# A change to a kernel

A Trainium2 kernel in raw Bass. Each change is traced through the code before it is run; then its result is given, and at the end why.

## The inputs

From the reference program:

~~~python
kernel_name = 'mk_adaln_d1_jaxref_r8_658952'
_drawn_inputs = setup_inputs
def setup_inputs(seed: int=0):
    np.random.seed(seed)
    _w = jnp.asarray
    def _L0_attn_setup():
        import jax, jax.numpy as jnp
        import numpy as np
        D = 128
        key = jax.random.key(seed)
        k0, k1, k2, k3 = jax.random.split(key, 4)
        x = jax.random.normal(k0, (4, 256, D), dtype=jnp.float32)
        Wk = jax.random.normal(k1, (D, D), dtype=jnp.float32) * 0.02
        Wq = jax.random.normal(k2, (D, D), dtype=jnp.float32) * 0.02
        Wv = jax.random.normal(k3, (D, D), dtype=jnp.float32) * 0.02
        return {'x': x, 'Wk': Wk, 'Wq': Wq, 'Wv': Wv}
    _L0_attn_in = _L0_attn_setup()
    def _L0_ffn_setup():
        import jax, jax.numpy as jnp
        import numpy as np
        B, S, H, E, K = (2, 128, 128, 8, 2)
        F = 4 * H
        key = jax.random.key(seed)
        ks = jax.random.split(key, 8)
        std = 0.02
        return {'x': jax.random.normal(ks[0], (B, S, H), jnp.float32), 'gate_w': jax.random.normal(ks[1], (E, H), jnp.float32) * (std / np.sqrt(H)), 'gate_bias': jnp.zeros((E,), jnp.float32), 'Wu': jax.random.normal(ks[2], (E, F, H), jnp.float32) * std, 'bu': jnp.zeros((E, F), jnp.float32), 'Wd': jax.random.normal(ks[3], (E, H, F), jnp.float32) * std, 'bd': jnp.zeros((E, H), jnp.float32), 'sWu': jax.random.normal(ks[4], (F, H), jnp.float32) * std, 'sbu': jnp.zeros((F,), jnp.float32), 'sWd': jax.random.normal(ks[5], (H, F), jnp.float32) * std, 'sbd': jnp.zeros((H,), jnp.float32)}
    _L0_ffn_in = _L0_ffn_setup()
    _L0_c = _w((lambda *s: np.random.randn(*s).astype(np.float32) * 0.05)(2, 128))
    _L0_wmod = _w((lambda *s: np.random.randn(*s).astype(np.float32) * 0.05)(128, 6 * 128) * 128 ** (-0.5))
    _d = {'L0_attn_x': _L0_attn_in['x'], 'L0_attn_Wk': _L0_attn_in['Wk'], 'L0_attn_Wq': _L0_attn_in['Wq'], 'L0_attn_Wv': _L0_attn_in['Wv'], 'L0_ffn_gate_w': _L0_ffn_in['gate_w'], 'L0_ffn_gate_bias': _L0_ffn_in['gate_bias'], 'L0_ffn_Wu': _L0_ffn_in['Wu'], 'L0_ffn_bu': _L0_ffn_in['bu'], 'L0_ffn_Wd': _L0_ffn_in['Wd'], 'L0_ffn_bd': _L0_ffn_in['bd'], 'L0_ffn_sWu': _L0_ffn_in['sWu'], 'L0_ffn_sbu': _L0_ffn_in['sbu'], 'L0_ffn_sWd': _L0_ffn_in['sWd'], 'L0_ffn_sbd': _L0_ffn_in['sbd'], 'L0_c': _L0_c, 'L0_wmod': _L0_wmod}
    _x0 = _d['L0_attn_x']
    _d['L0_attn_x'] = jax.random.normal(jax.random.fold_in(jax.random.key(seed), 1), (2, 2048, 128), dtype=_x0.dtype)
    del _x0
    return _d
def setup_inputs(seed=0):
    import zlib
    import numpy as np
    out = dict(_drawn_inputs(seed))
    spreads = {'L0_ffn_gate_bias': (0.0, 0.352),
     'L0_ffn_bu': (0.0, 0.8),
     'L0_ffn_bd': (0.0, 0.467),
     'L0_ffn_sbu': (0.0, 0.8),
     'L0_ffn_sbd': (0.0, 2.0)}
    factors = {'L0_attn_Wk': 8.0,
     'L0_attn_Wq': 8.0,
     'L0_attn_Wv': 8.0,
     'L0_ffn_gate_w': 5.202,
     'L0_ffn_Wu': 6.016,
     'L0_ffn_Wd': 5.437,
     'L0_ffn_sWu': 8.0,
     'L0_ffn_sWd': 8.0,
     'L0_c': 2.695,
     'L0_wmod': 2.765}
    for name, (base, spread) in spreads.items():
        noise = np.random.default_rng([zlib.crc32(name.encode()), seed]).standard_normal(out[name].shape)
        drawn = base * np.exp(spread * noise) if base else spread * noise
        out[name] = jnp.asarray(drawn.astype(out[name].dtype))
    for name, factor in factors.items():
        out[name] = (out[name] * factor).astype(out[name].dtype)
    return out
~~~

## The kernel

This version passes the check below. Parts that the changes do not touch are left out, as marked.

~~~python
from contextlib import ExitStack
import concourse.bass as bass
from concourse import mybir
ALU = mybir.AluOpType
ACT = mybir.ActivationFunctionType
F32 = mybir.dt.float32
F32R = mybir.dt.float32r
AX_X = mybir.AxisListType.X
P = 128
BLOCK = 512
TPB = BLOCK // P
MASKED = -1.0e30
LN_EPS = 1e-5
PROJECT_AHEAD = 4
def pair_order(batches, pairs):
    return [(b, p) for b in range(batches) for p in range(pairs)]
class Steps:
    def __init__(self, base=0):
        self.base, self.n = base, 0
    def next(self):
        self.n += 1
        return self.base + self.n
def adaln_attention_moe(nc, x, Wk, Wq, Wv, gate_w, gate_bias, Wu, bu, Wd, bd, sWu, sbu, sWd, sbd, c, wmod, out):
    NB, SEQ, D = x.shape
    E, F, _ = Wu.shape
    assert D == P and SEQ % BLOCK == 0 and F % P == 0
    NT = SEQ // P
    NQ = SEQ // BLOCK
    TILES = NB * NT
    FC = F // P
    SLOTS = E + 1
    NBLK = NB * NQ
    SUM_LAG = 3
    SCALE = float(D) ** -0.5
    NPAIR = NT // 2
    PAIR = 2 * P
    ORDER = pair_order(NB, NPAIR)
    TILE = [(b, 2 * p + t) for b, p in ORDER for t in range(2)]
    NTILE = len(TILE)
    assert NTILE == TILES
    def chunks(i):
        return range(TILE[i][1] // TPB + 1)
    def key_tiles(i, k):
        t = TILE[i][1]
        return TPB if k < t // TPB else t % TPB + 1
    CHUNK = [0]
    for i in range(NTILE):
        CHUNK.append(CHUNK[-1] + len(chunks(i)))
    NCH = CHUNK[NTILE]
    TURN_LAG = 1
    EXP_LEAD = 1
    def turned_in(i):
        return i - TURN_LAG if 0 <= i - TURN_LAG < NTILE else None
    def pv_of(i):
        n = i - 2 - TURN_LAG
        return (n // 2, n % 2) if 0 <= n < NTILE else None
    def added_at(r):
        return 2 * r + 4 + TURN_LAG
    def added_in(i):
        n = i - 4 - TURN_LAG
        return n // 2 if n % 2 == 0 and 0 <= n < NTILE else None
    FIRST = [(TILE.index((b, q * TPB)), b, q) for b in range(NB) for q in range(NQ)]
    BLOCKS = [(b, q) for _, b, q in sorted(FIRST)]
    STARTS = []
    for first, b, q in sorted(FIRST, reverse=True):
        STARTS.insert(0, min([first - PROJECT_AHEAD] + [n - 2 for n in STARTS[:1]]))
    STARTS[1] = min(STARTS[1], STARTS[0] + 2)
    NUMBER = {block: n for n, block in enumerate(BLOCKS)}
    LAST_TILE = [TILE.index((b, q * TPB + TPB - 1)) for b, q in BLOCKS]
    QRING = 3
    assert all(LAST_TILE[n - QRING] < STARTS[n] + 1 + QK for n in range(QRING, len(BLOCKS)) for QK in (1,))
    def phase(i, lag):
        return STARTS.index(i - lag) if i - lag in STARTS else None
    FINISH = [(added_at(ORDER.index((b, 2 * q + 1))), b, q) for b in range(NB) for q in range(NQ)]
    DONE = [(b, q) for _, b, q in sorted(FINISH)]
    DONE_AT = [at for at, _, _ in sorted(FINISH)]
    def second(i, lag):
        return DONE_AT.index(i - lag) if i - lag in DONE_AT else None
    FIRST_STEP = STARTS[0] - 3
    STEPS = DONE_AT[-1] + 5
    X_STATS, X_NORM, X_T, X_QK, X_V = -3, -1, 0, 1, 2
    Y_STATS, Y_NORM, Y_T, Y_GATE = 0, 2, 3, 4
    def weights_in(i):
        return {STARTS[0] - 1: 0, WEIGHTS_1: 1}.get(i)
    WEIGHTS_1 = 3
    assert WEIGHTS_1 < STARTS[BLOCKS.index((1, 0))] + X_V
    SHARED_AT = [NTILE + TURN_LAG, DONE_AT[-1], DONE_AT[-1] + Y_NORM, DONE_AT[-1] + Y_T]
    assert DONE == [(b, q) for b in range(NB) for q in range(NQ)]
    Y_BANK = (4, 7)
    RING = 5
    ring = []
    for i in range(FIRST_STEP, STEPS):
        if phase(i, X_QK) is not None:
            ring += [("q", phase(i, X_QK), 0), ("k", phase(i, X_QK), 0)]
        if phase(i, X_V) is not None:
            ring += [("v", phase(i, X_V), 0)]
        if 0 <= i < NTILE:
            ring += [("s", i, k) for k in chunks(i)]
        if weights_in(i) is not None:
            ring += [("w", weights_in(i), j) for j in range(2)]
    SLOT = {item: n for n, item in enumerate(ring)}
    turn = []
    for i in range(FIRST_STEP, STEPS):
        if phase(i, X_T) is not None:
            turn.append(("x", phase(i, X_T), 0))
        if added_in(i) is not None:
            turn.append(("o", added_in(i), 0))
        if second(i, Y_GATE) is not None:
            turn.append(("g", second(i, Y_GATE), 0))
        if second(i, Y_T) is not None:
            turn.append(("y", second(i, Y_T), 0))
        if turned_in(i) is not None:
            turn += [("p", turned_in(i), k) for k in chunks(turned_in(i))]
    TURN = {item: n for n, item in enumerate(turn)}
    def on_act(c):
        return c % 2 == 0
    def act_turns(c):
        return sum(on_act(n) for n in range(c))
    def dve_turns(c):
        return c - act_turns(c)
    ROW_BU, ROW_BD = 0, SLOTS * FC
    ROW_GATE = ROW_BD + SLOTS
    ROWS = ROW_GATE + E
    assert ROWS <= P
    SA, CA, GA, SB, CB, GB = range(6)
    MOD_PART = [slice(0, 2), slice(2, 6)]
    w_dram = nc.dram_tensor("route_scratch", (NB, NT, E, P), F32, kind="Internal").ap()
    with ExitStack() as ctx:
        def sb(name, shape, dt=F32):
            return ctx.enter_context(nc.sbuf_tensor(name, shape, dt))
        def sem(name):
            return ctx.enter_context(nc.semaphore(name))
        bank = [ctx.enter_context(nc.psum_tensor(f"bank{i}", [P, BLOCK], F32)) for i in range(8)]
# ... lines 134 to 150 left out
        EPS, MINUS_HALF, THREE_HALVES = range(3)
# ... lines 152 to 154 left out
        rstd = sb("rstd", [P, 2, TPB])
        xn = sb("xn", [P, 2, BLOCK])
        xn2 = sb("xn2", [P, BLOCK])
        hT = sb("hT", [P, 2, BLOCK])
# ... lines 159 to 171 left out
        row_sum = sb("row_sum", [P, 2])
        row_inv = sb("row_inv", [P, 2])
        oT = sb("oT", [P, 2, PAIR])
        raw = sb("raw", [P, 2, 2, F])
        up_hi = sb("up_hi", [P, 2, F], F32R)
        up_lo = sb("up_lo", [P, 2, F], F32R)
        down_hi = sb("down_hi", [P, 2, FC * P], F32R)
        down_lo = sb("down_lo", [P, 2, FC * P], F32R)
        logits = sb("logits", [P, TILES * E])
        mod_raw = [bank[4][:, 0:6 * NB], bank[7][:, 0:6 * NB]]
        wmod_sb = probs[:, 0, 0:6 * P]
        wqkv = probs[:, 1, 0:3 * P]
        a_sb = probs[:, :, :]
        a_hi = kq_hi[:, 0:2 * FC * BLOCK].rearrange("p (u f) -> p u f", u=2)
        a_lo = kq_lo[:, 0:2 * FC * BLOCK].rearrange("p (u f) -> p u f", u=2)
        raw_up, raw_down = raw[:, 0, :, :], raw[:, 1, :, :]
        v_of = [v_sb[:, :], raw[:, :, :, :].rearrange("p j s f -> p (j s f)")]
        PCH = 2 * SEQ // BLOCK
        probs_at = probs[:, :, :].rearrange("p u (c k) -> p (u c) k", k=BLOCK)
        assert SEQ == FC * BLOCK and NT * PAIR == TILES * P and NB == 2
        acc = probsT[:, 0, :]
        w_bc = probsT[:, 1, :].rearrange("p (b t) -> p b t", b=NB)
        yw = xn
        accg = hT
        work = [v_sb[:, n * TILES * E:(n + 1) * TILES * E] for n in range(7)]
# ... lines 197 to 211 left out
        pool_step = sem("pool_step")
        xn_ready, xT_done = sem("xn_ready"), sem("xT_done")
        h_hi_done, h_lo_done = sem("h_hi_done"), sem("h_lo_done")
        qk_done, v_mm, qk_hi_done, qk_lo_done, v_done = sem("qk_done"), sem("v_mm"), sem("qk_hi_done"), sem("qk_lo_done"), sem("v_done")
# ... lines 216 to 219 left out
        h2_lo_done, gate_done, logit_done = sem("h2_lo_done"), sem("gate_done"), sem("logit_done")
# ... lines 221 to 225 left out
        START = 1
# ... lines 227 to 231 left out
        def tok(tile, n=1):
            return bass.ds(tile * P, n * P)
        def k_cols(n):
            b, q = BLOCKS[n]
            return slice(b * SEQ + q * BLOCK, b * SEQ + (q + 1) * BLOCK)
        def q_cols(n, tile=0, tiles=TPB):
            at = TILES * P + n % QRING * BLOCK + tile * P
            return slice(at, at + tiles * P)
        def mod(j, b):
            return mods[:, j * NB + b:j * NB + b + 1]
        def wmod_part(part):
            return slice(MOD_PART[part].start * P, MOD_PART[part].stop * P)
        block = ctx.enter_context(nc.Block())
        @block.sync
        def _(sync):
            def load_raw(s, up, down):
                sync.dma_start(raw_up[:, s % 2, :].rearrange("p (f h) -> p f h", f=FC),
                               up.rearrange("(f p) h -> p f h", p=P)).then_inc(raw_in[s % 2], 16)
                sync.dma_start(raw_down[:, s % 2, :], down).then_inc(raw_in[s % 2], 16)
            def load_x(n):
                b, q = BLOCKS[n]
                at = slice(q * TPB, (q + 1) * TPB)
                sync.dma_start(x_view[:, b, at, :], x_tiles[:, b, at, :]).then_inc(x_in[n], 16)
            load_x(0)
            load_raw(0, sWu, sWd)
            load_x(1)
            for at, src in ((ROW_BU, sbu.rearrange("(c f) -> c f", f=P)),
                            (ROW_BU + FC, bu.rearrange("e (c f) -> (e c) f", f=P)),
                            (ROW_BD, sbd.rearrange("(o h) -> o h", o=1)),
                            (ROW_BD + 1, bd), (ROW_GATE, gate_w)):
                sync.dma_start(rows[at:at + src.shape[0], :], src).then_inc(rows_in, 16)
            sync.dma_start(wmod_sb[:, wmod_part(1)], wmod[:, wmod_part(1)]).then_inc(wmod_in[1], 16)
            load_x(2)
# ... lines 265 to 275 left out
            def load_weights_bc(s, e, b):
                sync.dma_start(w_bc[:, b, :].rearrange("p (n t) -> p n t", n=NT),
                               w_dram[b, :, e, :].rearrange("n (o t) -> o n t", o=1).broadcast_to([P, NT, P])
                               ).then_inc(w_bc_in[b], 16)
# ... lines 280 to 341 left out
        def _(pe):
            def transpose4(dst, src, n=TPB):
                for t in range(n):
                    last = nc.tensor.transpose(dst[:, t * P:(t + 1) * P], src[:, t * P:(t + 1) * P], ident[:, :])
                return last
            def three(dst, w_hi, w_lo, m_hi, m_lo, start, stop):
                nc.tensor.matmul(dst, w_hi, m_hi, start=start, stop=False)
                nc.tensor.matmul(dst, w_hi, m_lo, start=False, stop=False)
                return nc.tensor.matmul(dst, w_lo, m_hi, start=False, stop=stop)
            def weights_T(s, loads, dst=lambda j: bank[5 + j]):
                pe.wait_ge(raw_in[s % 2], 32 * loads)
                for j, src in ((0, raw_up), (1, raw_down)):
                    transpose4(dst(j), src[:, s % 2, :], FC).then_inc(wT_done, 1)
            def rows_to_columns():
                pe.wait_ge(pool_ready, 6)
                pe.wait_ge(rows_in, 16 * 5)
                nc.tensor.transpose(bank[6][:, 0:ROWS], rows[0:ROWS, :], ident[0:ROWS, 0:ROWS]).then_inc(rows_T, 1)
            def modulation(part):
                pe.wait_ge(silu_ready, 1)
                pe.wait_ge(wmod_in[part], 16)
                for j in range(6)[MOD_PART[part]]:
                    last = nc.tensor.matmul(mod_raw[part][:, j * NB:(j + 1) * NB], wmod_sb[:, j * P:(j + 1) * P],
                                            silu[:, 3, :], start=True, stop=True)
                last.then_inc(mod_mm, 1)
            def wait_turn(item):
                n = TURN[item]
                if n >= 2:
                    kind, i, k = turn[n - 2]
                    if kind == "x":
                        pe.wait_ge(h_hi_done, i + 1)
                    elif kind == "o":
                        pe.wait_ge(x1_done, i + 1)
                    elif kind == "y":
                        pe.wait_ge(h2T_ready, i + 1)
                    elif kind == "g":
                        pe.wait_ge(logit_done, i + 1)
                    elif on_act(CHUNK[i] + k):
                        pe.wait_ge(pT_act, act_turns(CHUNK[i] + k) + 1)
                    else:
                        pe.wait_ge(pT_dve, dve_turns(CHUNK[i] + k) + 1)
                return bank[RING + n % 2]
            def wait_ring(item):
                n = SLOT[item]
                if n >= RING:
                    kind, i, k = ring[n - RING]
                    if kind == "v":
                        pe.wait_ge(v_done, i + 1)
                    elif kind == "s":
                        pe.wait_ge(exp_done, CHUNK[i] + k + 1)
                    elif kind == "w":
                        pe.wait_ge(w_lo_done, 2 * i + k + 1)
                    else:
                        pe.wait_ge(qk_lo_done, 2 * i + (kind == "k") + 1)
                return bank[n % RING]
            def x_T(n):
                pe.wait_ge(xn_ready, n + 1)
                if n == 1:
                    pe.wait_ge(cols_ready, 1)
                transpose4(wait_turn(("x", n, 0)), xn[:, n % 2, :]).then_inc(xT_done, 1)
            def project_qk(n):
                pe.wait_ge(h_lo_done, n + 1)
                if n == 0:
                    pe.wait_ge(consts_r, 3)
                for j in range(2):
                    w = slice(j * P, (j + 1) * P)
                    three(wait_ring(("qk"[j], n, 0))[:, :], wqkv_hi[:, w], wqkv_lo[:, w], hT_hi[:, n % 2, :],
                          hT_lo[:, n % 2, :], True, True).then_inc(qk_done, 1)
            def project_v(n):
                w = slice(2 * P, 3 * P)
                dst = wait_ring(("v", n, 0))
                for t in range(TPB):
                    ts = slice(t * P, (t + 1) * P)
                    last = three(dst[:, ts], hT_hi[:, n % 2, ts], hT_lo[:, n % 2, ts], wqkv_hi[:, w],
                                 wqkv_lo[:, w], True, True)
                last.then_inc(v_mm, 1)
# ... lines 417 to 424 left out
                    k_at = slice(b * SEQ + k * BLOCK, b * SEQ + k * BLOCK + n)
                    nc.tensor.matmul(dst[:, 0:n], kq_hi[:, q_at], kq_hi[:, k_at], start=True, stop=False)
                    if k == t // TPB:
                        nc.tensor.matmul(dst[:, n - P:n], ident_r[:, :], mask_r[:, :], start=False, stop=False)
                    nc.tensor.matmul(dst[:, 0:n], kq_hi[:, q_at], kq_lo[:, k_at], start=False, stop=False)
                    nc.tensor.matmul(dst[:, 0:n], kq_lo[:, q_at], kq_hi[:, k_at], start=False,
                                     stop=True).then_inc(score_done, 1)
            def probs_T(i):
                for k in chunks(i):
                    dst = wait_turn(("p", i, k))
                    pe.wait_ge(exp_done, CHUNK[i] + k + 1)
                    transpose4(dst, probs_at[:, (CHUNK[i] + k) % PCH, :], key_tiles(i, k)).then_inc(pT_done, 1)
            def pv(r, half):
                b, p = ORDER[r]
                if half == 0:
                    pe.wait_ge(v_done, NUMBER[b, p // 2] + 1)
                    if r:
                        pe.wait_ge(oT_ready, r)
                    else:
                        pe.wait_ge(mods_ready, 2)
                    pe.wait_ge(pT_act, act_turns(CHUNK[2 * r + 2]))
                    pe.wait_ge(pT_dve, dve_turns(CHUNK[2 * r + 2]))
                for j in range(half * (p + 1), (half + 1) * (p + 1)):
                    lo = P if j == 2 * p + 1 else 0
                    mm = nc.tensor.matmul(bank[7][:, lo:PAIR], v_of[b][:, j * P:(j + 1) * P],
                                          probsT[:, r % 2, j * PAIR + lo:(j + 1) * PAIR], start=(j == 0),
                                          stop=(j == 2 * p + 1))
                if half:
                    mm.then_inc(pv_done, 1)
            def o_T(r):
                dst = wait_turn(("o", r, 0))
                pe.wait_ge(oT_ready, r + 1)
                transpose4(dst, oT[:, r % 2, :], 2).then_inc(oTT_done, 1)
            def x2_T(n):
                dst = wait_turn(("y", n, 0))
                pe.wait_ge(x2n_ready, n + 1)
                transpose4(dst, xn2[:, :]).then_inc(x2T_done, 1)
            def gate(n):
                dst = wait_turn(("g", n, 0))
                pe.wait_ge(h2T_ready, n + 1)
                for t in range(TPB):
                    last = nc.tensor.matmul(dst[:, t * E:(t + 1) * E], h2T[:, t * P:(t + 1) * P],
                                            cols[:, ROW_GATE:ROW_GATE + E], start=True, stop=True)
                last.then_inc(gate_done, 1)
            def up(s, u, blk, at):
                for f in range(FC):
                    fs = slice(f * P, (f + 1) * P)
                    if not (isinstance(u, int) and u < 1):
                        pe.wait_ge(gelu_done, FC * u - FC + f + 1)
                    three(bank[f][:, :], up_hi[:, s % 2, fs], up_lo[:, s % 2, fs], h2_hi[:, bass.ds(at, BLOCK)],
                          h2_lo[:, bass.ds(at, BLOCK)], True, True).then_inc(up_done, 1)
            def down(s, u, par):
                if not (isinstance(u, int) and u < 2):
                    pe.wait_ge(yw_ready, START + u - 1)
                for f in range(FC):
                    if f % 2 == 0:
                        pe.wait_ge(a_lo_done, 2 * u + f // 2 + 1)
                    fs, at = slice(f * P, (f + 1) * P), slice(f * BLOCK, (f + 1) * BLOCK)
                    mm = three(bank[Y_BANK[par]][:, :], down_hi[:, s % 2, fs], down_lo[:, s % 2, fs],
                               a_hi[:, par, at], a_lo[:, par, at], f == 0, f == FC - 1)
                mm.then_inc(down_done, 1)
# ... lines 486 to 492 left out
                    weights_T(s + 1, loads)
                with pe.Fori(1, NBLK // 2) as it:
                    up(s, base + it * 2, 0, it * (2 * BLOCK))
                    down(s, base + it * 2 - 1, 1)
                    up(s, base + it * 2 + 1, 1, it * (2 * BLOCK) + BLOCK)
                    down(s, base + it * 2, 0)
            def shared_unit(n):
                if n == 0:
                    pe.wait_ge(w_lo_done, 2)
                pe.wait_ge(h2_lo_done, n + 1)
                up(0, n, n % 2, n * BLOCK)
                if n > 0:
                    down(0, n - 1, (n - 1) % 2)
            for i in range(FIRST_STEP, STEPS):
                if i == FIRST_STEP:
                    pe.wait_ge(pool_ready, 6)
                    pe.wait_ge(c_in, 16)
                    nc.tensor.transpose(bank[2][:, 0:NB], c_rows[:, :], ident[0:NB, 0:NB]).then_inc(c_T, 1)
                    modulation(0)
# ... lines 512 to 532 left out
                if weights_in(i) is not None:
                    weights_T(weights_in(i), 1, lambda j: wait_ring(("w", weights_in(i), j)))
                if i in SHARED_AT:
                    shared_unit(SHARED_AT.index(i))
            pe.wait_ge(logit_done, NBLK)
            for n in range(len(SHARED_AT), NBLK):
                shared_unit(n)
                if n == NBLK - 2:
# ... lines 541 to 551 left out
            def sum_T(n):
                pe.wait_ge(accg_ready, n + 1)
                if n >= 2:
                    pe.wait_ge(out_ready, n - 1)
                transpose4(bank[5 + n % 2], accg[:, n % 2, :]).then_inc(accT_done, 1)
            base = (SLOTS - 1) * NBLK
            pe.wait_ge(w_lo_done, 2 * SLOTS)
            for n in range(NBLK):
                up(SLOTS - 1, base + n, n % 2, n * BLOCK)
                down(SLOTS - 1 if n else SLOTS - 2, base + n - 1, (n - 1) % 2)
                if n >= SUM_LAG:
                    sum_T(n - SUM_LAG)
# ... lines 564 to 567 left out
        def _(act):
            act.dma_start(c_rows[:, :], c).then_inc(c_in, 16)
            act.dma_start(wmod_sb[:, wmod_part(0)], wmod[:, wmod_part(0)]).then_inc(wmod_in[0], 16)
            for j, w in enumerate((Wq, Wk, Wv)):
                act.dma_start(wqkv[:, j * P:(j + 1) * P], w).then_inc(qkv_in, 16)
            def weights_hi(s, n_slot, src=lambda j: bank[5 + j]):
                for j, dst in ((0, up_hi), (1, down_hi)):
                    act.wait_ge(wT_done, 2 * n_slot + j + 1)
                    nc.scalar.copy(dst[:, s % 2, :], src(j)[:, :]).then_inc(w_hi_done, 1)
            act.wait_ge(c_T, 1)
            nc.scalar.activation(silu[:, 0, :], bank[2][:, 0:NB], ACT.Exp, scale=-1.0).then_inc(silu_exp, 1)
            def h_hi(n):
                b = BLOCKS[n][0]
                act.wait_ge(xT_done, n + 1)
                if n >= 2:
                    act.wait_ge(h_lo_done, n - 1)
                    act.wait_ge(v_mm, n - 1)
                if n == 0:
                    act.wait_ge(mods_ready, 1)
                src = bank[RING + TURN[("x", n, 0)] % 2]
                nc.scalar.activation(hT[:, n % 2, :], src[:, :], ACT.Identity, bias=mod(SA, b), scale=mod(CA, b))
                nc.scalar.activation(hT_hi[:, n % 2, :], src[:, :], ACT.Identity, bias=mod(SA, b),
                                     scale=mod(CA, b)).then_inc(h_hi_done, 1)
            def qk_high(n):
                act.wait_ge(qk_done, 2 * n + 1)
                if n >= QRING:
                    act.wait_ge(score_done, CHUNK[LAST_TILE[n - QRING] + 1])
                nc.scalar.activation(kq_hi[:, q_cols(n)], bank[SLOT["q", n, 0] % RING][:, :], ACT.Copy,
                                     scale=SCALE).then_inc(qk_hi_done, 1)
                act.wait_ge(qk_done, 2 * n + 2)
                nc.scalar.copy(kq_hi[:, k_cols(n)], bank[SLOT["k", n, 0] % RING][:, :]).then_inc(qk_hi_done, 1)
            def v_out(n):
                b, q = BLOCKS[n]
                act.wait_ge(v_mm, n + 1)
                nc.scalar.copy(v_of[b][:, q * BLOCK:(q + 1) * BLOCK],
                               bank[SLOT["v", n, 0] % RING][:, :]).then_inc(v_done, 1)
            def exps(i, k):
                c = CHUNK[i] + k
                if k == 0:
                    act.wait_ge(neg_max_ready, i + 1)
                if c >= PCH:
                    act.wait_ge(pT_done, c - PCH + 1)
                n = key_tiles(i, k) * P
                nc.scalar.activation(probs_at[:, c % PCH, 0:n], bank[SLOT["s", i, k] % RING][:, 0:n], ACT.Exp,
                                     bias=neg_max[:, i:i + 1],
                                     accum_out=exp_sum[:, i, k:k + 1]).then_inc(exp_done, 1)
            def probs_out(i, k):
                c = CHUNK[i] + k
                act.wait_ge(pT_done, c + 1)
                if i >= 4:
                    act.wait_ge(pv_done, i // 2 - 1)
                n = key_tiles(i, k)
                at = i % 2 * P
                dst = probsT[:, i // 2 % 2, :].rearrange("p (j t) -> p j t", t=PAIR)
                src = bank[RING + TURN["p", i, k] % 2][:, 0:n * P].rearrange("p (j t) -> p j t", t=P)
                nc.scalar.copy(dst[:, TPB * k:TPB * k + n, at:at + P], src).then_inc(pT_act, 1)
            def o_out(r):
                act.wait_ge(pv_done, r + 1)
                if r == 0:
                    act.wait_ge(mods_ready, 2)
                if r >= 2:
                    act.wait_ge(oTT_done, r - 1)
                nc.scalar.activation(oT[:, r % 2, :], bank[7][:, 0:PAIR], ACT.Copy,
                                     scale=mod(GA, ORDER[r][0])).then_inc(oT_ready, 1)
            def h2(n):
                b, q = DONE[n]
                act.wait_ge(x2T_done, n + 1)
                if n >= 1:
                    act.wait_ge(gate_done, n)
                    act.wait_ge(h2_lo_done, n)
                src = bank[RING + TURN["y", n, 0] % 2]
                nc.scalar.activation(h2T[:, :], src[:, :], ACT.Identity, bias=mod(SB, b), scale=mod(CB, b))
                nc.scalar.activation(h2_hi[:, tok(b * NT + q * TPB, TPB)], src[:, :], ACT.Identity,
                                     bias=mod(SB, b), scale=mod(CB, b)).then_inc(h2T_ready, 1)
            def gelus(s, u, par):
                for f in range(FC):
                    act.wait_ge(up_done, FC * u + f + 1)
                    if f % 2 == 0 and not (isinstance(u, int) and u < 2):
                        act.wait_ge(a_lo_done, 2 * u + f // 2 - 3)
                    nc.scalar.activation(a_sb[:, par, f * BLOCK:(f + 1) * BLOCK], bank[f][:, :], ACT.Gelu,
                                         bias=bias_now[:, s % 2, f:f + 1]).then_inc(gelu_done, 1)
            def shared_unit(n):
                if n == 0:
                    act.wait_ge(biases_ready, 1)
                gelus(0, n, n % 2)
                if n >= 2:
                    act.wait_ge(down_done, n - 1)
                act.wait_ge(gelu_done, FC * (n + 1))
                nc.scalar.copy(a_hi[:, n % 2, 2 * BLOCK:4 * BLOCK], a_sb[:, n % 2, 2 * BLOCK:4 * BLOCK]).then_inc(a_hi_act, 1)
            for i in range(FIRST_STEP, STEPS):
# ... lines 658 to 674 left out
                if s is not None:
                    weights_hi(s, s, lambda j: bank[SLOT["w", s, j] % RING])
                if i in SHARED_AT:
                    shared_unit(SHARED_AT.index(i))
            act.wait_ge(logit_done, NBLK)
            nc.scalar.activation(work[0], logits[:, :], ACT.Exp, scale=-1.0).then_inc(sig_exp, 1)
            for n in range(len(SHARED_AT), NBLK):
                shared_unit(n)
            def slot(s, base, n_slot, prefetch):
                act.wait_ge(w_lo_done, 2 * n_slot + 2)
                gelus(s, base, 0)
                gelus(s, base + 1, 1)
                if prefetch:
                    act.wait_ge(down_done, base)
                    weights_hi(s + 1, n_slot + 1)
                with act.Fori(1, NBLK // 2) as it:
                    for par in range(2):
                        gelus(s, base + it * 2 + par, par)
# ... lines 693 to 696 left out
            def scale_sum(n):
                act.wait_ge(acc_done, START + (SLOTS - 2) * NBLK + n + 1)
                if n >= 2:
                    act.wait_ge(accT_done, n - 1)
                nc.scalar.activation(accg[:, n % 2, :], acc[:, n * BLOCK:(n + 1) * BLOCK], ACT.Copy,
                                     scale=mod(GB, n // NQ)).then_inc(accg_ready, 1)
# ... lines 703 to 710 left out
        def _(dve):
            dve.sem_inc(yw_ready, START)
            def weights_lo(s, n_slot, src=lambda j: bank[5 + j]):
                if not isinstance(n_slot, int) or n_slot > 1:
                    nc.vector.tensor_copy(bias_now[:, s % 2, :], cols[:, bass.ds(n_slot * FC + ROW_BU, FC)])
                for j, hi, lo in ((0, up_hi, up_lo), (1, down_hi, down_lo)):
                    dve.wait_ge(w_hi_done, 2 * n_slot + j + 1)
                    nc.vector.tensor_tensor(lo[:, s % 2, :], src(j)[:, :], hi[:, s % 2, :].bitcast(F32),
                                            ALU.subtract).then_inc(w_lo_done, 1)
# ... lines 720 to 723 left out
            def silu_of_c():
                dve.wait_ge(silu_exp, 1)
                nc.vector.tensor_scalar(silu[:, 1, :], silu[:, 0, :], 1.0, None, ALU.add).then_inc(dve_step, 1)
                dve.wait_ge(dve_step, step.next())
                nc.vector.reciprocal(silu[:, 2, :], silu[:, 1, :]).then_inc(dve_step, 1)
                dve.wait_ge(dve_step, step.next())
                nc.vector.tensor_tensor(silu[:, 3, :], silu[:, 2, :], bank[2][:, 0:NB], ALU.mult).then_inc(silu_ready, 1)
            def columns():
                dve.wait_ge(rows_T, 1)
                nc.vector.tensor_copy(cols[:, :], bank[6][:, 0:ROWS]).then_inc(cols_ready, 1)
                dve.wait_ge(cols_ready, 1)
                nc.vector.tensor_copy(bias_now[:, :, :], cols[:, ROW_BU:ROW_BU + 2 * FC].rearrange("p (s f) -> p s f", s=2)
                                      ).then_inc(biases_ready, 1)
            def projection_weights():
                dve.wait_ge(qkv_in, 48)
                nc.vector.tensor_copy(wqkv_hi[:, :], wqkv[:, :]).then_inc(consts_r, 1)
                dve.wait_ge(consts_r, 2)
                nc.vector.tensor_tensor(wqkv_lo[:, :], wqkv[:, :], wqkv_hi[:, :].bitcast(F32), ALU.subtract).then_inc(consts_r, 1)
            def shift_and_scale(src, shift, scale):
                nc.vector.tensor_copy(mods[:, shift * NB:(shift + 1) * NB], src[:, shift * NB:(shift + 1) * NB])
                return nc.vector.tensor_scalar(mods[:, scale * NB:(scale + 1) * NB], src[:, scale * NB:(scale + 1) * NB],
                                               1.0, None, ALU.add)
            def first_mods():
                dve.wait_ge(mod_mm, 1)
                shift_and_scale(mod_raw[0], SA, CA).then_inc(mods_ready, 1)
            def other_mods():
                dve.wait_ge(mod_mm, 2)
                shift_and_scale(mod_raw[1], SB, CB)
                assert (GA, GB) == (2, 5)
                gates, raw_gates = (ap.rearrange("p (g j b) -> p g j b", g=2, b=NB)[:, :, GA, :] for ap in (mods[:, :], mod_raw[1]))
                nc.vector.tensor_scalar(gsign[:, :, :], raw_gates, 0.0, 2.0, ALU.is_ge, ALU.mult).then_inc(dve_step, 1)
                dve.wait_ge(dve_step, step.next())
# ... lines 756 to 761 left out
            def signal(instruction):
                instruction.then_inc(dve_step, 1)
                return step.next()
            turns, pending = [0], {}
            def take_statistics(which, b, q):
                for t in range(TPB):
                    last = nc.vector.bn_stats(stats[:, which, t, :], x_sb[:, tok(b * NT + q * TPB + t)])
                pending["stats", which] = signal(last)
            def take_moments(which):
                dve.wait_ge(dve_step, pending.pop(("stats", which)))
                for t in range(TPB):
                    last = nc.vector.bn_aggr(moments[:, which, t, :], stats[:, which, t, :])
                last.then_inc(moments_ready, 1)
                turns[0] += 1
                pending["rstd", which] = turns[0]
            def normalise(dst, which, b, q):
                dve.wait_ge(rstd_ready, pending.pop(("rstd", which)))
                for t in range(TPB):
                    last = nc.vector.tensor_scalar(dst[:, t * P:(t + 1) * P], x_sb[:, tok(b * NT + q * TPB + t)],
                                                   moments[:, which, t, 0:1], rstd[:, which, t:t + 1],
                                                   ALU.subtract, ALU.mult)
                return last
            def x_statistics(n):
                dve.wait_ge(x_in[n], 16)
                take_statistics(0, *BLOCKS[n])
            def x_norm(n):
                if n >= 2:
                    dve.wait_ge(xT_done, n - 1)
                normalise(xn[:, n % 2, :], 0, *BLOCKS[n]).then_inc(xn_ready, 1)
            def h_low(n):
                dve.wait_ge(h_hi_done, n + 1)
                if n >= 2:
                    dve.wait_ge(v_mm, n - 1)
                nc.vector.tensor_tensor(hT_lo[:, n % 2, :], hT[:, n % 2, :], hT_hi[:, n % 2, :].bitcast(F32),
                                        ALU.subtract).then_inc(h_lo_done, 1)
            def qk_low(n):
                at = q_cols(n)
                dve.wait_ge(qk_hi_done, 2 * n + 1)
                nc.vector.scalar_tensor_tensor(out=kq_lo[:, at], in0=bank[SLOT["q", n, 0] % RING][:, :], scalar=SCALE,
                                               in1=kq_hi[:, at].bitcast(F32), op0=ALU.mult,
                                               op1=ALU.subtract).then_inc(qk_lo_done, 1)
                at = k_cols(n)
                dve.wait_ge(qk_hi_done, 2 * n + 2)
                nc.vector.tensor_tensor(kq_lo[:, at], bank[SLOT["k", n, 0] % RING][:, :],
                                        kq_hi[:, at].bitcast(F32), ALU.subtract).then_inc(qk_lo_done, 1)
            def row_max(i):
                many = len(chunks(i)) > 1
                for k in chunks(i):
                    n = key_tiles(i, k) * P
                    dve.wait_ge(score_done, CHUNK[i] + k + 1)
                    dst = chunk_max[:, i % 2, k:k + 1] if many else neg_max[:, i:i + 1]
                    last = nc.vector.tensor_reduce(dst, bank[SLOT["s", i, k] % RING][:, 0:n], AX_X, ALU.max,
                                                   negate=not many)
                if many:
                    dve.wait_ge(dve_step, signal(last))
                    last = nc.vector.tensor_reduce(neg_max[:, i:i + 1], chunk_max[:, i % 2, 0:len(chunks(i))], AX_X,
                                                   ALU.max, negate=True)
                last.then_inc(neg_max_ready, 1)
            def probs_out(i, k):
                c = CHUNK[i] + k
                dve.wait_ge(pT_done, c + 1)
                if i >= 4:
                    dve.wait_ge(pv_done, i // 2 - 1)
                n = key_tiles(i, k)
                at = i % 2 * P
                dst = probsT[:, i // 2 % 2, :].rearrange("p (j t) -> p j t", t=PAIR)
                src = bank[RING + TURN["p", i, k] % 2][:, 0:n * P].rearrange("p (j t) -> p j t", t=P)
                nc.vector.tensor_copy(dst[:, TPB * k:TPB * k + n, at:at + P], src).then_inc(pT_dve, 1)
            def residual(r):
                b, p = ORDER[r]
                dve.wait_ge(dve_step, pending.pop("inv"))
                dve.wait_ge(oTT_done, r + 1)
                src = bank[RING + TURN["o", r, 0] % 2]
                for t in range(2):
                    at = tok(b * NT + 2 * p + t)
                    last = nc.vector.scalar_tensor_tensor(out=x_sb[:, at], in0=src[:, t * P:(t + 1) * P],
                                                          scalar=row_inv[:, t:t + 1], in1=x_sb[:, at],
                                                          op0=ALU.mult, op1=ALU.add)
                last.then_inc(x1_done, 1)
            def x2_statistics(n):
                b, q = DONE[n]
                dve.wait_ge(x1_done, ORDER.index((b, 2 * q + 1)) + 1)
                take_statistics(1, b, q)
            def x2_norm(n):
                if n >= 1:
                    dve.wait_ge(x2T_done, n)
                normalise(xn2[:, :], 1, *DONE[n]).then_inc(x2n_ready, 1)
            def h2_low(n):
                b, q = DONE[n]
                at = tok(b * NT + q * TPB, TPB)
                dve.wait_ge(h2T_ready, n + 1)
                nc.vector.tensor_tensor(h2_lo[:, at], h2T[:, :], h2_hi[:, at].bitcast(F32),
                                        ALU.subtract).then_inc(h2_lo_done, 1)
            def logits_out(n):
                b, q = DONE[n]
                dve.wait_ge(gate_done, n + 1)
                if n == 0:
                    dve.wait_ge(gate_b_in, 16)
                at = slice((b * NQ + q) * TPB * E, (b * NQ + q + 1) * TPB * E)
                nc.vector.tensor_tensor(logits[:, at].rearrange("p (n e) -> p n e", e=E),
                                        bank[RING + TURN["g", n, 0] % 2][:, 0:TPB * E].rearrange("p (n e) -> p n e", e=E),
                                        gate_b[:, :].rearrange("p (o e) -> p o e", o=1).broadcast_to([P, TPB, E]),
                                        ALU.add).then_inc(logit_done, 1)
            def per_expert(ap):
                return ap.rearrange("p (n o) -> p n o", o=1).broadcast_to([P, TILES, E])
            count = down_count[:, :].rearrange("p (o e) -> p o e", o=1).broadcast_to([P, TILES, E])
            def route_scores():
                dve.wait_ge(sig_exp, 1)
                nc.vector.tensor_scalar(score, score, 1.0, None, ALU.add).then_inc(dve_step, 1)
                dve.wait_ge(dve_step, step.next())
                nc.vector.reciprocal(score, score).then_inc(dve_step, 1)
                dve.wait_ge(dve_step, step.next())
# ... lines 874 to 889 left out
            def route_weights():
# ... lines 891 to 899 left out
                dve.wait_ge(dve_step, step.next())
                for n, pick in enumerate((pick1, pick2)):
                    last = nc.vector.tensor_tensor(pick, pick, per_expert(best[:, n, :]), ALU.mult)
                last.then_inc(dve_step, 1)
# ... lines 904 to 906 left out
            def split(u, par, helped=False):
                for h in range(FC // 2):
# ... lines 909 to 912 left out
                    if helped and h == 1:
                        dve.wait_ge(a_hi_act, u + 1)
                    else:
                        chunk = u + 1 if helped else 2 * u + h + 1 - NBLK
                        nc.vector.tensor_copy(a_hi[:, par, at], a_sb[:, par, at]).then_inc(a_hi_done, 1)
                        dve.wait_ge(a_hi_done, chunk)
                    nc.vector.tensor_tensor(a_lo[:, par, at], a_sb[:, par, at], a_hi[:, par, at].bitcast(F32),
                                            ALU.subtract).then_inc(a_lo_done, 1)
            def weigh(u, par, blk, n_slot, shared):
                dve.wait_ge(down_done, u + 1)
                bias = cols[:, bass.ds(n_slot + ROW_BD, 1)]
                if shared:
                    nc.vector.tensor_scalar(acc[:, bass.ds(blk * BLOCK, BLOCK)], bank[Y_BANK[par]][:, :], bias, 0.1,
                                            ALU.add, ALU.mult).then_inc(yw_ready, 1)
                else:
                    if not (isinstance(u, int) and u < NBLK + 2):
                        dve.wait_ge(acc_done, START + u - NBLK - 1)
                    w = w_bc[:, :, :].rearrange("p b t -> p (b t)")[:, bass.ds(blk * BLOCK, BLOCK)]
                    nc.vector.scalar_tensor_tensor(out=yw[:, par, :], in0=bank[Y_BANK[par]][:, :], scalar=bias, in1=w,
                                                   op0=ALU.add, op1=ALU.mult).then_inc(yw_ready, 1)
# ... lines 933 to 946 left out
            def shared_unit(n):
                split(n, n % 2, True)
                if n > 0:
                    weigh(n - 1, (n - 1) % 2, n - 1, 0, True)
# ... lines 951 to 1013 left out
            def add_sum(n):
                dve.wait_ge(accT_done, n + 1)
                at = slice(n * BLOCK, (n + 1) * BLOCK)
                nc.vector.tensor_tensor(x_sb[:, at], bank[5 + n % 2][:, :], x_sb[:, at], ALU.add).then_inc(out_ready, 1)
# ... lines 1018 to 1028 left out
_INS = ['L0_attn_x', 'L0_attn_Wk', 'L0_attn_Wq', 'L0_attn_Wv', 'L0_ffn_gate_w', 'L0_ffn_gate_bias', 'L0_ffn_Wu',
        'L0_ffn_bu', 'L0_ffn_Wd', 'L0_ffn_bd', 'L0_ffn_sWu', 'L0_ffn_sbu', 'L0_ffn_sWd', 'L0_ffn_sbd', 'L0_c', 'L0_wmod']
def kernel(**inputs):
# ... lines 1032 to 1037 left out
    for name in _INS:
        a = _np.ascontiguousarray(inputs[name])
        arrays[f"in_{name}_dram"] = a
        args.append(nc.dram_tensor(f"in_{name}_dram", a.shape, _mybir.dt.from_np(a.dtype), kind="ExternalInput").ap())
    shape = inputs["L0_attn_x"].shape
    args.append(nc.dram_tensor("out_0_dram", shape, _mybir.dt.float32, kind="ExternalOutput").ap())
# ... lines 1044 to 1047 left out
~~~

## The check

Each version is built for the chip and then run in the instruction-level simulator with its race detector on. The run must end, and the outputs must be finite and agree with the reference within bounds. A version can fail by a data race, a semaphore race, a deadlock, NaN or inf, wrong values, a read of memory that it has not written, or a refusal by the build. The simulator fills memory that was never written with NaN and refuses most reads of bytes that still belong to an earlier tile.

## Change 1, to the kernel above

~~~diff
--- before.py
+++ after.py
@@ -11,7 +11,7 @@
 TPB = BLOCK // P
 MASKED = -1.0e30
 LN_EPS = 1e-5
-PROJECT_AHEAD = 4
+PROJECT_AHEAD = 5
 def pair_order(batches, pairs):
     return [(b, p) for b in range(batches) for p in range(pairs)]
 class Steps:
@@ -87,7 +87,7 @@
     SHARED_AT = [NTILE + TURN_LAG, DONE_AT[-1], DONE_AT[-1] + Y_NORM, DONE_AT[-1] + Y_T]
     assert DONE == [(b, q) for b in range(NB) for q in range(NQ)]
     Y_BANK = (4, 7)
-    RING = 5
+    RING, TURNS = 4, 3
     ring = []
     for i in range(FIRST_STEP, STEPS):
         if phase(i, X_QK) is not None:
@@ -178,7 +178,7 @@
         down_hi = sb("down_hi", [P, 2, FC * P], F32R)
         down_lo = sb("down_lo", [P, 2, FC * P], F32R)
         logits = sb("logits", [P, TILES * E])
-        mod_raw = [bank[4][:, 0:6 * NB], bank[7][:, 0:6 * NB]]
+        mod_raw = [bank[RING - 1][:, 0:6 * NB], bank[7][:, 0:6 * NB]]
         wmod_sb = probs[:, 0, 0:6 * P]
         wqkv = probs[:, 1, 0:3 * P]
         a_sb = probs[:, :, :]
@@ -365,8 +365,8 @@
                 last.then_inc(mod_mm, 1)
             def wait_turn(item):
                 n = TURN[item]
-                if n >= 2:
-                    kind, i, k = turn[n - 2]
+                if n >= TURNS:
+                    kind, i, k = turn[n - TURNS]
                     if kind == "x":
                         pe.wait_ge(h_hi_done, i + 1)
                     elif kind == "o":
@@ -379,7 +379,7 @@
                         pe.wait_ge(pT_act, act_turns(CHUNK[i] + k) + 1)
                     else:
                         pe.wait_ge(pT_dve, dve_turns(CHUNK[i] + k) + 1)
-                return bank[RING + n % 2]
+                return bank[RING + n % TURNS]
             def wait_ring(item):
                 n = SLOT[item]
                 if n >= RING:
@@ -584,7 +584,7 @@
                     act.wait_ge(v_mm, n - 1)
                 if n == 0:
                     act.wait_ge(mods_ready, 1)
-                src = bank[RING + TURN[("x", n, 0)] % 2]
+                src = bank[RING + TURN[("x", n, 0)] % TURNS]
                 nc.scalar.activation(hT[:, n % 2, :], src[:, :], ACT.Identity, bias=mod(SA, b), scale=mod(CA, b))
                 nc.scalar.activation(hT_hi[:, n % 2, :], src[:, :], ACT.Identity, bias=mod(SA, b),
                                      scale=mod(CA, b)).then_inc(h_hi_done, 1)
@@ -619,7 +619,7 @@
                 n = key_tiles(i, k)
                 at = i % 2 * P
                 dst = probsT[:, i // 2 % 2, :].rearrange("p (j t) -> p j t", t=PAIR)
-                src = bank[RING + TURN["p", i, k] % 2][:, 0:n * P].rearrange("p (j t) -> p j t", t=P)
+                src = bank[RING + TURN["p", i, k] % TURNS][:, 0:n * P].rearrange("p (j t) -> p j t", t=P)
                 nc.scalar.copy(dst[:, TPB * k:TPB * k + n, at:at + P], src).then_inc(pT_act, 1)
             def o_out(r):
                 act.wait_ge(pv_done, r + 1)
@@ -635,7 +635,7 @@
                 if n >= 1:
                     act.wait_ge(gate_done, n)
                     act.wait_ge(h2_lo_done, n)
-                src = bank[RING + TURN["y", n, 0] % 2]
+                src = bank[RING + TURN["y", n, 0] % TURNS]
                 nc.scalar.activation(h2T[:, :], src[:, :], ACT.Identity, bias=mod(SB, b), scale=mod(CB, b))
                 nc.scalar.activation(h2_hi[:, tok(b * NT + q * TPB, TPB)], src[:, :], ACT.Identity,
                                      bias=mod(SB, b), scale=mod(CB, b)).then_inc(h2T_ready, 1)
@@ -825,13 +825,13 @@
                 n = key_tiles(i, k)
                 at = i % 2 * P
                 dst = probsT[:, i // 2 % 2, :].rearrange("p (j t) -> p j t", t=PAIR)
-                src = bank[RING + TURN["p", i, k] % 2][:, 0:n * P].rearrange("p (j t) -> p j t", t=P)
+                src = bank[RING + TURN["p", i, k] % TURNS][:, 0:n * P].rearrange("p (j t) -> p j t", t=P)
                 nc.vector.tensor_copy(dst[:, TPB * k:TPB * k + n, at:at + P], src).then_inc(pT_dve, 1)
             def residual(r):
                 b, p = ORDER[r]
                 dve.wait_ge(dve_step, pending.pop("inv"))
                 dve.wait_ge(oTT_done, r + 1)
-                src = bank[RING + TURN["o", r, 0] % 2]
+                src = bank[RING + TURN["o", r, 0] % TURNS]
                 for t in range(2):
                     at = tok(b * NT + 2 * p + t)
                     last = nc.vector.scalar_tensor_tensor(out=x_sb[:, at], in0=src[:, t * P:(t + 1) * P],
@@ -859,7 +859,7 @@
                     dve.wait_ge(gate_b_in, 16)
                 at = slice((b * NQ + q) * TPB * E, (b * NQ + q + 1) * TPB * E)
                 nc.vector.tensor_tensor(logits[:, at].rearrange("p (n e) -> p n e", e=E),
-                                        bank[RING + TURN["g", n, 0] % 2][:, 0:TPB * E].rearrange("p (n e) -> p n e", e=E),
+                                        bank[RING + TURN["g", n, 0] % TURNS][:, 0:TPB * E].rearrange("p (n e) -> p n e", e=E),
                                         gate_b[:, :].rearrange("p (o e) -> p o e", o=1).broadcast_to([P, TPB, E]),
                                         ALU.add).then_inc(logit_done, 1)
             def per_expert(ap):
~~~

### Trace

1. Hunks in order.
 - `PROJECT_AHEAD` 4 to 5: moves `STARTS`, `FIRST_STEP`, and the positions of x, q, k, v and slot-0 weight items.
 - `RING, TURNS = 4, 3`: ring becomes banks 0-3, turn banks become 4, 5, 6 (were 0-4 and 5, 6).
 - `mod_raw[0]`: bank 4 to bank 3.
 - `wait_turn`: distance and modulus 2 to `TURNS`.
 - Readers `h_hi`, `probs_out` (ACT), `h2`, `probs_out` (DVE), `residual`, `logits_out`: modulus 2 to `TURNS`.
 - Unchanged: `Y_BANK = (4, 7)`, `bank[f]` in `up`, `bank[6]` in `rows_to_columns`, `bank[5 + j]`.

2. Schedule. Block first tiles are 0, 4, ..., 28. Subtracting 5 gives -5, -1, 3, 7, 11, 15, 19, 23; `STARTS[1]` becomes min(-1, -3) = -3. `FIRST_STEP` is -8. Asserts: `WEIGHTS_1 < STARTS[4] + X_V` is 3 < 13; the `QRING` one at n = 3 is 3 < 9, at n = 4 it is 7 < 13, at n = 7 it is 19 < 25. They hold.

3. Do all users of the turn bank agree on the modulus? PE returns `bank[RING + n % TURNS]`; each of the six readers uses the same expression with its own item. `wait_turn` looks at `turn[n - TURNS]`, the previous holder of that bank, and waits on its reader's increment (`h_hi_done`, `x1_done`, `h2T_ready`, `logit_done`, `pT_act` or `pT_dve`). Consistent within the ring of turns.

4. Does `mod_raw[0]` in bank 3 collide with the first ring user? Ring items: w(0,0), w(0,1) are slots 0, 1 at step -6; q0, k0 slots 2, 3 at step -4; v0 slot 4; q1, k1 slots 5, 6; v1 slot 7; s(0,0) slot 8. k0 takes bank 3 with no ring wait (3 < 4). `project_qk(0)` has `pe.wait_ge(h_lo_done, n + 1)`; `h_low(0)` waits `h_hi_done`, and `h_hi(0)` has `act.wait_ge(mods_ready, 1)`, which `first_mods` raises after reading bank 3. Ordered by that chain. Bank 2 with `c_T` is covered by it as well: the silu readers precede the modulation.

5. Is `bank[6]` of `rows_to_columns` still guarded? x0 is turn 0 (bank 4), x1 turn 1 (bank 5), and p(0,0) at step 1 is turn 2 (bank 6). `x_T(1)` waits `cols_ready` 1, raised by the DVE copy out of bank 6, and PE reaches p(0,0) afterwards. Closed by `if n == 1: pe.wait_ge(cols_ready, 1)`.

6. Can a four-bank ring block? A tile has at most four chunks, so all its scores fit. s(14,0) waits for exp of s(13,0), which needs tile 13's scores and `pT_done` of an earlier chunk. At step 12, q4 and k4 precede four scores, so s(12,3) waits `qk_lo_done` of k4; the old spacing already made a last chunk wait on q in such a step, and `qk_low` does q and k together. At step 13, v4 precedes four scores, and s(13,3) now waits `v_done` 5. That is harmless if ACT issues `v_out(4)` before `exps(13, 0)`; the ACT step body (lines 658 to 674) is left out, so this stays open and is not counted as a finding.

7. Early ring wait: v0 in bank 0 waits `w_lo_done` 1, reached from `weights_T(0)` at step -6 and `weights_hi`/`weights_lo`. Nothing printed in those depends on v0. No cycle visible.

8. Bank 4 is now a turn bank, while `Y_BANK[0]` is also 4. Do the two uses overlap in time? `DONE_AT` = 2r+5 at r = 1, 3, ..., 15: 7, 11, ..., 31, 35. So `SHARED_AT` = [33, 35, 37, 38]. `shared_unit(1)` at step 35 runs `down(0, 0, 0)`, writing bank 4; `shared_unit(3)` at 38 runs `down(0, 2, 0)`, bank 4 again. Turn items run on until step 39 (g7).

9. Numbering the tail. Turn items: 8 x, 16 o, 8 g, 8 y and 80 p, total 120, numbers 0 to 119. From the end: g7 (step 39) is 119, bank 6; y7 (step 38) is 118, bank 5; in step 35 the list adds o15 then g6, so g6 is 117 and o15 is 116; 117 % 3 = 0, bank 4; o15 is bank 6. y6 (step 34) is 115, bank 5; o14 (step 33) is 114, bank 4. p(31,3) is 113.

10. So in step 35 PE runs `gate(6)` into bank 4 and then, at the printed tail of the same step, `shared_unit(1)`, whose `down(0, 0, 0)` also writes bank 4. The reader of g6 is DVE `logits_out(6)`, which raises `logit_done` to 7. What makes `down(0, 0, 0)` wait for it? `wait_turn` is not called. In `down`, `yw_ready` is skipped for u < 2; the only wait is `pe.wait_ge(a_lo_done, 2 * u + f // 2 + 1)`, values 1 and 2. In `up(0, 1, ...)`: `gelu_done` 1 to 4. In `shared_unit(1)`: `h2_lo_done` 2. `pe.wait_ge(logit_done, NBLK)` comes only after the step loop.

11. Could `a_lo_done` 1 and 2 imply `logits_out(6)`? Those increments are by `split(0, 0, True)` in DVE `shared_unit(0)`. PE and ACT run unit 0 at step 33; `logits_out(6)` needs `gate_done` 7, which PE raises at step 35. The DVE step body (lines 951 to 1013) is left out, but with DVE following the same steps, split 0 precedes `logits_out(6)` in its queue, so `a_lo_done` 2 says nothing of that read. `gelu_done` comes from ACT, which shows no wait on `logit_done` before the loop ends. No chain orders the read of bank 4 before the matmul with start=True.

12. Severity: `logits_out(6)` reads `bank[4][:, 0:32]` on all partitions; `down` writes all 512 columns there. The Trainium skill's PSUM page says a TensorE write and a VectorE access in one bank and quadrant must be kept apart by a semaphore, and the hardware does not arbitrate. In the old layout bank 4 belonged to the score ring, whose last readers finish before `probs_T(31)` at step 32 passes its `exp_done` wait, and turn banks were 5 and 6, so the overlap is new.

13. The other bank-4 uses in the tail. o14 (114) is followed by g6, which waits `x1_done` 15. `down(0, 2, 0)` at step 38 waits `yw_ready` 2, from `weigh(0)`, in DVE's unit 1. Items 118 and 119 avoid bank 4, so `weigh` is not overwritten by a turn. `weights_T` into banks 5 and 6 comes after `logit_done` reaches `NBLK`. Bank 7 keeps its role.

14. Weighing. Reader indices, the bank-3 move and the schedule hold. Step 10 is an unordered PE write against a DVE read of bank 4 at step 35, present unless the unseen DVE body delays split 0 past `logits_out(6)`. The step 13 order of `v_out` against `exps` could deadlock earlier but is only possible. The expected first failure is a data race on bank 4 between `down(0, 0, 0)` and `logits_out(6)`.

Verdict before the run: it fails with a data race (chance of passing: 11 in 100).

### Result

The version failed with a data race.

~~~text
PsumBankConflict: PSUM bank conflict (core 0): DVE READ(bank4) and the earlier PE WRITE(bank4) both use PSUM bank 4, partitions 0-31, and nothing orders them: the earlier instruction is PE instruction #1006 and engine DVE is only synchronized with PE instructions through #988.
Prior Instruction I-1879 :  PE Matmult out=[dt.float32@bank4_set:[[512, 128], [1, 512]]] in=[dt.float32r@kq_hi_set+512:[[5632, 128], [1, 512]], dt.float32r@down_lo_set+128:[[1024, 128], [1, 128]]] start_tensor_calc=False stop_tensor_calc=False tile_size=(128, 128) tile_position=(0, 0) 
Current Instruction I-4977 : DVE TensorTensor wait:S[gate_done]>=7 out=[dt.float32@logits_set+192:[[256, 128], [1, 32]]] in=[dt.float32@bank4_set:[[512, 128], [1, 32]], dt.float32@gate_b_set:[[8, 128], [0, 4], [1, 8]]] op=AluOpType.add  update:S[logit_done]++1
~~~

## Trying a fix

Step 10 found it: `logits_out(6)`, DVE I-4977 waiting `gate_done` 7, reads bank 4 while I-1879, PE #1006 of `down(0, 0, 0)`, writes it; DVE knows PE only through #988. The repair must make that `down` wait for `logit_done` 7, or `NBLK - 1`.

~~~diff
--- before.py
+++ after.py
@@ -502,4 +502,6 @@
                 pe.wait_ge(h2_lo_done, n + 1)
                 up(0, n, n % 2, n * BLOCK)
+                if n == 1:
+                    pe.wait_ge(logit_done, NBLK - 1)
                 if n > 0:
                     down(0, n - 1, (n - 1) % 2)
~~~

The wait puts the DVE read before the first write of bank 4 in `down(0, 0, 0)`. Its risk is a deadlock, but DVE reached `logits_out(6)` knowing PE only through #988, before this `down`, so `weigh(0)` should come later in its queue. The last turns, 118 and 119, use banks 5 and 6. Only a fault in the unprinted tail seems left, and the score ring had already run through. Chance of passing: 90 in 100.

The patched version passed the check.

The run confirms that `pe.wait_ge(logit_done, NBLK - 1)` orders the read before `down(0, 0, 0)` and that no deadlock follows; the patched version was not run on a chip. The patch cures the fault and keeps three turn banks. The wait stands after `up(0, 1, ...)`, so it holds back only that `down` and what PE issues after it. The count 7 is chosen by hand for this schedule, in which g6 is the last turn in bank 4. The order of `weigh(0)` in the forecast was inferred, since the DVE step body is left out.

## Why change 1 failed

The deciding rule, from the check's message and the Trainium skill's PSUM page, is that a TensorE write and a VectorE read of one bank and quadrant must be ordered by a semaphore. Before change 1 the turns held banks 5 and 6 only, so no turn shared bank 4 with `Y_BANK[0]`. By that page a chip can raise a collision error and give wrong reads.

The trace in hindsight. The forecast was right, for the right cause. Steps 8 to 11 decided it, and they hold; a recount confirms 120 turns and 80 chunks.

Steps 6, 11 and 14 leaned on left-out step bodies. The first run settles these doubts in the simulator: it reached `gate_done` 7, so the possible block on v4 in schedule step 13 did not occur, and the DVE body did not order split 0 after `logits_out(6)`. The patched version keeps the four-bank ring and does not deadlock.

To carry over. When a rotating PSUM ring is widened or moved, list every fixed use of the banks it gains, here `Y_BANK`, and number the ring items near each such use, at both ends of the ring. Where a ring item and a fixed use on different engines share a bank and quadrant, look for a chain of waits that orders them.
